# A change to a kernel

A Trainium2 kernel in raw Bass. Each change is traced through the code before it is run; then its result is given, and at the end why.

## The inputs

The reference program's inputs, by name, type and shape:

~~~text
x: float32 [8, 112, 256]
ctx_1024: float32 [8, 375, 256]
mask_Bx1xSxS2_bk1: bool [8, 1, 112, 375]
g_xattn: float32 [1]
g_ffn: float32 [1]
L0_xattn_Wq: float32 [256, 256]
L0_xattn_bq: float32 [256]
L0_xattn_Wk: float32 [256, 256]
L0_xattn_bk: float32 [256]
L0_xattn_Wv: float32 [256, 256]
L0_xattn_bv: float32 [256]
L0_xattn_Wo: float32 [256, 256]
L0_xattn_bo: float32 [256]
L0_ffn_W1: float32 [256, 64]
L0_ffn_b1: float32 [64]
L0_ffn_W2: float32 [64, 8]
L0_ffn_b2: float32 [8]
L0_ffn_Wa: float32 [8, 256, 1024]
L0_ffn_Wb: float32 [8, 1024, 256]
~~~

## The kernel

This version passes the check below. Parts that the changes do not touch are left out, as marked.

~~~python
from contextlib import ExitStack
import concourse.bass as bass
from concourse import mybir
F32 = mybir.dt.float32
F16 = mybir.dt.float16
BF16 = mybir.dt.bfloat16
U8 = mybir.dt.uint8
U32 = mybir.dt.uint32
ALU = mybir.AluOpType
ACT = mybir.ActivationFunctionType
AX = mybir.AxisListType
B, SQ, D, SK = 8, 112, 256, 375
NH, HD = 16, 16
DT = D // 128
KC = 3
CK = SK // KC
PAIRS = NH // 2
COUPLES = PAIRS // 2
HP = PAIRS // 2
QUAD = 4 * SQ
KROW = PAIRS * SK + 8
FF, NZ, RH, TOPK = 1024, 8, 64, 3
# ... lines 23 to 28 stand in the diff
PARTS = 8
NPART = NZ * PARTS
RING = 6
PRING = 5
ROUTES = ((0, B - 3), (B - 3, 3))
VC = HD + 1
ST_BANKS = (2, 3)
O_BANK = 5
MISC_BANKS, TAIL_BANKS = (4, 6, 7), (6, 7)
def parts_at(b, slot):
    at = 0
    for i in range(-1, B):
        for j in range(4):
# ... lines 42 to 44 left out
            at += n
    return range(0)
def there(b):
    return 0 <= b < B
# ... lines 49 to 58 stand in the diff
TAIL = (("X2T", B - 2), ("OT", B - 1), ("ON", B - 1), ("OP", B - 1), ("X2T", B - 1), ("H", 1), ("L", 1), ("W", 1))
FREED = {
    "V0": lambda i: ("v_done", 2 * i + 1), "V1": lambda i: ("v_done", 2 * i + 2), "XT": lambda i: ("xt_done", i + 1),
    "X2T": lambda i: ("pooled_done", i + 1), "BO": lambda i: ("bo_ready", 1), "MX0": lambda i: ("ms_done", 2 * i + 1),
# ... lines 63 to 68 left out
class Spare:
# ... lines 70 to 79 left out
        self.at = {name: i for i, name in enumerate(names)}
        self.names, self.banks = names, banks
    def bank(self, name):
        return self.banks[self.at[name]]
    def full(self, name):
        return self.at[name] + 1
# ... lines 86 to 95 left out
class Steps:
    def __init__(self, eng, sem):
        self.eng, self.sem, self.n = eng, sem, 0
    def link(self, ins):
        ins.then_inc(self.sem, 1)
        self.n += 1
        self.eng.wait_ge(self.sem, self.n)
def need(eng, sem, n):
    if n > 0:
        eng.wait_ge(sem, n)
def flamingo_layer(nc, x, ctx, mask, g_xattn, g_ffn, Wq, bq, Wk, bk, Wv, bv, Wo, bo,
                   W1, b1, W2, b2, Wa, Wb, out):
    with ExitStack() as stack:
        def sb(name, shape, dt=F32):
            return stack.enter_context(nc.sbuf_tensor(name, shape, dt))
        def sem(name):
# ... lines 112 to 117 stand in the diff
        wb = sb("wb", [128, NZ * 2 * FT * D], F16)
        stage = sb("stage", [128, RING, PART])
        wqkvo = sb("wqkvo", [128, 4, DT, D])
# ... lines 121 to 127 left out
        b2_r = sb("b2_r", [B, NZ])
        gates = sb("gates", [128, 2])
# ... lines 130 to 151 stand in the diff
        xr = sb("xr", [SQ, 2, D])
        x2 = sb("x2", [SQ, D])
        rows = sb("rows", [SQ, D])
# ... lines 155 to 166 left out
        nmr2 = sb("nmr2", [SQ, 1])
        pooled = sb("pooled", [128, DT, B])
# ... lines 169 to 189 stand in the diff
        wst3 = wqkvo[:, 0:3, :, :].rearrange("p n t d -> p (n t d)").bitcast(F16)
        wst1 = qbd[:, 0, :, :, :].rearrange("p e j f -> p (e j f)")[:, 0:CHUNK]
        ob = [kst_flat[0:SQ, 2 * FF + 2 * D * i:2 * FF + 2 * D * (i + 1)].bitcast(F32) for i in range(2)]
        rb = [xa[:], kst_flat[0:SQ, 2 * FF + 4 * D:2 * FF + 6 * D].bitcast(F32)]
        hT = stage[:].rearrange("p a f -> p (a f)")[:, 0:2 * FT * SQ].bitcast(F16).rearrange("p (a f) -> p a f", a=2)
# ... lines 195 to 204 stand in the diff
                 "wst_done g1_done gelu_done hthi_done htlo_done g2_done y_done r_loaded0 r_loaded1 x2b_loaded0 x2b_loaded1 out_written0 out_written1").split()
# ... lines 206 to 211 stand in the diff
        out_written = [s["out_written0"], s["out_written1"]]
        part_loaded = [s["part_loaded%d" % i] for i in range(RING // 2)]
        def tile(b, g, c):
            return (b * COUPLES + g) * KC + c
# ... lines 216 to 219 left out
        def spare_bank(name):
            return bank[:, spare.bank(name), :]
        def part_dst(k, hl):
            z, q = k // PARTS, k % PARTS
            t = wa if q < 4 else wb
            at = z * (4 * CHUNK) + hl * (2 * CHUNK) + (q % 4) * PART
            return t[:, at:at + PART]
        def full(eng, name):
            eng.wait_ge(s["misc_full"], spare.full(name))
        block = stack.enter_context(nc.Block())
        @block.sync
        def _(sp):
# ... lines 232 to 252 left out
            def write_k(b, t):
                if there(b):
                    sp.wait_ge(s["klo_done"], b * 2 + t + 1)
                    sp.dma_start(k_scr[b, t, :, :, :, :].rearrange("i a j f -> j i a f"),
                                 k_hl[:, t, :, :]).then_inc(k_written[t], 16)
            def read_q(b, h):
                if there(b):
                    sp.wait_ge(s["q_written"], b * 64 + 64)
                    need(sp, s["pe_st"], tile(b - 2, 2 * h + 2, 0))
                    need(sp, s["dve_max"], s1_no(b - 2, 4 * h + 4, 0))
                    run = PAIRS * SQ
                    for e in range(2):
                        sp.dma_start(qbd[64 * e:64 * e + 64, b % 2, e, HP * h:HP * h + HP, :].rearrange("p j f -> p (j f)"),
                                     bass.AP(q_scr.tensor, (b * DT + e) * (HD * 2 * run) + HP * h * SQ,
                                             [[run, 2 * HD], [0, 2], [1, HP * SQ]])).then_inc(kq_in[b % 2][h], 16)
            def read_k(b, h):
                if there(b):
                    need(sp, s["pe_st"], tile(b - 2, 2 * h + 2, 0))
                    need(sp, s["dve_max"], s1_no(b - 2, 4 * h + 4, 0))
                    for e in range(2):
                        sp.wait_ge(k_written[e], b * 16 + 16)
                        for i in range(2):
# ... lines 275 to 280 stand in the diff
                    sp.dma_start(xr[:, b % 2, :], x[b, :, :]).then_inc(xr_loaded[b % 2], 16)
            def store_r(b):
                if there(b):
                    sp.wait_ge(s["res_done"], b + 1)
                    sp.dma_start(r_scr[b, :, :], xr[:, b % 2, :]).then_inc(s["r_written"], 16)
            def store_x2(b):
                if there(b):
                    sp.wait_ge(s["x2lo_done"], b + 1)
                    sp.dma_start(x2_scr[b, :, :], x2T[:].rearrange("p a f -> p (a f)")).then_inc(s["x2_written"], 16)
            def load_r(b):
                sp.wait_ge(s["r_written"], b * 16 + 16)
                sp.dma_start(rb[b % 2], r_scr[b, :, :]).then_inc(r_loaded[b % 2], 16)
            def load_x2(b):
                sp.wait_ge(s["x2_written"], b * 16 + 16)
                sp.dma_start(x2b[:, b % 2, :], x2_scr[b, :, :]).then_inc(x2b_loaded[b % 2], 16)
            def store_index(g):
                sp.wait_ge(s["idx_done"], g + 1)
                b0, n = ROUTES[g]
                sp.dma_start(idx_row[:, b0 * TOPK:(b0 + n) * TOPK], pidx[g][0:n, 0:TOPK]).then_inc(s["idx_loaded"], 16)
            def store_out(b):
                sp.wait_ge(s["y_done"], b + 1)
                sp.dma_start(out[b, :, :], ob[b % 2]).then_inc(out_written[b % 2], 16)
            load_x(0)
            load_ctx(0)
# ... lines 305 to 321 stand in the diff
                    load_r(0)
# ... lines 323 to 330 stand in the diff
            load_r(1)
            store_x2(B - 2)
# ... lines 333 to 344 left out
            for i in range(2):
                sp.wait_ge(out_written[i], 16 * (B // 2))
        @block.gpsimd
        def _(pool):
            g = nc.gpsimd
            chain = Steps(pool, s["pool_chain"])
# ... lines 351 to 362 left out
            def scale_part(k):
                st = stage[:, k % RING, :]
# ... lines 365 to 369 left out
            def norm(ve_, nm_, rstd_, nmr_, ready, n, signal):
                pool.wait_ge(ready, n)
                chain.link(g.tensor_tensor(rstd_[:, :], ve_[:, :], half[0:SQ, :], ALU.pow))
                g.tensor_tensor(nmr_[:, :], nm_[:, :], rstd_[:, :], ALU.mult).then_inc(signal, 1)
# ... lines 374 to 379 left out
            def add_bo(b):
                if there(b):
                    pool.wait_ge(s["bo_ready"], 1)
                    pool.wait_ge(xr_loaded[b % 2], 16 * (b // 2) + 16)
                    g.tensor_tensor(xr[:, b % 2, :], xr[:, b % 2, :], bo_r[0:SQ, :], ALU.add).then_inc(s["xr_ready"], 1)
            chain.link(g.memset(half[:, :], -0.5))
            chain.link(g.memset(ident[:, :], 0.0))
            g.affine_select(out=ident[:, :], in_=ident[:, :], compare_op=ALU.not_equal, fill=1.0,
                            base=0, pattern=[[-1, 128]], channel_multiplier=1).then_inc(s["ident_ready"], 1)
            norm1(0)
# ... lines 390 to 405 stand in the diff
            g.dma_start(b1_c[:, :], b1.rearrange("(p o) -> p o", o=1), allow_slow_non_contiguous=True).then_inc(s["const_loaded"], 16)
            g.dma_start(b2_r[:, :], bass.AP(b2.tensor, 0, [[0, B], [1, NZ]])).then_inc(s["const_loaded"], 16)
            for b in range(-2, B):
                for slot in range(4):
# ... lines 410 to 426 left out
        def _(act):
# ... lines 428 to 430 left out
            a.dma_start(bk_c[:, :], bk.rearrange("(t p) -> p t", p=128), allow_slow_non_contiguous=True).then_inc(s["bk_loaded"], 16)
            a.dma_start(bq_c[:, :], bq.rearrange("(t p) -> p t", p=128), allow_slow_non_contiguous=True).then_inc(s["bq_loaded"], 16)
            a.dma_start(bv_c[:, :], bv.rearrange("(t p) -> p t", p=128), allow_slow_non_contiguous=True).then_inc(s["bv_loaded"], 16)
            a.dma_start(gates[:, 0:1], bass.AP(g_xattn.tensor, 0, [[0, 128], [1, 1]])).then_inc(s["g_loaded"], 16)
            a.dma_start(gates[:, 1:2], bass.AP(g_ffn.tensor, 0, [[0, 128], [1, 1]])).then_inc(s["g_loaded"], 16)
            a.dma_start(wqkvo[:, 3, :, :], view_w(Wo)).then_inc(s["wo_loaded"], 16)
            def exp_tile(b, g, c):
                if there(b):
# ... lines 439 to 445 stand in the diff
                    if b > 0:
                        full(act, ("OT", b - 1))
                    a.activation(o_sb[:, :], bank[:, O_BANK, 0:QUAD], ACT.Copy).then_inc(s["act_o"], 1)
            def xt_copy(b):
                if there(b):
                    name = ("XT", b)
                    full(act, name)
                    a.activation(tT[:, :], spare_bank(name)[:, 0:DT * SQ], ACT.Copy).then_inc(s["xt_done"], 1)
            def ot_copy(b):
                if there(b):
                    name = ("ON", b)
                    full(act, name)
                    a.activation(tT[:, :], spare_bank(name)[:, 0:DT * SQ], ACT.Copy).then_inc(s["ot_done"], 1)
            def x2_hi(b):
                if there(b):
                    name = ("X2T", b)
                    full(act, name)
                    need(act, s["x2_written"], b * 16)
                    a.activation(x2T[:, 0, :], spare_bank(name)[:, 0:DT * SQ], ACT.Copy).then_inc(s["x2hi_done"], 1)
            def mask_bias(b):
                if there(b):
# ... lines 467 to 473 stand in the diff
                    a.activation(xa[:, :], xa[:, :], ACT.Identity, bias=nmr[:, :], scale=rstd[:, :]).then_inc(s["xn_done"], 1)
            def normed2(b):
                if there(b):
                    act.wait_ge(s["ln2_rstd"], b + 1)
                    need(act, s["res_done"], b)
                    if b > 0:
                        full(act, ("X2T", b - 1))
                    a.activation(x2[:, :], xr[:, b % 2, :], ACT.Identity, bias=nmr2[:, :], scale=rstd2[:, :]).then_inc(s["x2_done"], 1)
            def v_copy(b, half_):
# ... lines 483 to 492 stand in the diff
                act.wait_ge(s["gates_ready"], 1)
                act.wait_ge(s["wo_loaded"], 16)
                wo = wqkvo[:, 3, :, :].rearrange("p t n -> p (t n)")
                a.activation(wo, wo, ACT.Copy, scale=tgate[:, 0:1]).then_inc(s["wo_scaled"], 1)
            def max_copy(b, h):
# ... lines 498 to 511 stand in the diff
                    full(act, name)
                    need(act, s["q_written"], b * 64)
                    for t in range(DT):
                        a.activation(q_hl[:, t, 0, :], spare_bank(name)[:, t * SQ:(t + 1) * SQ], ACT.Identity,
                                     bias=bq_c[:, t:t + 1]).then_inc(s["qhi_done"], 1)
            def k_hi(b, t):
                if there(b):
# ... lines 519 to 521 left out
                    a.activation(k_hl[:, t, 0, :], spare_bank(name)[:, 0:SK], ACT.Identity, bias=bk_c[:, t:t + 1]).then_inc(s["khi_done"], 1)
            def w_hi(k):
                if 0 <= k < NPART:
                    act.wait_ge(s["scaled"], k + 1)
                    a.activation(part_dst(k, 0), stage[:, k % RING, :], ACT.Copy).then_inc(s["hi_done"], 1)
            def route_hidden(g):
# ... lines 528 to 530 left out
                a.activation(h_s[:, 0:n], spare_bank(("H", g))[0:RH, 0:n], ACT.Tanh, bias=b1_c[:, :], scale=1.0 / SQ).then_inc(s["h_act"], 1)
            def route_exp(g):
                n = ROUTES[g][1]
                act.wait_ge(s["nmx_done"], g + 1)
                a.activation(ez[0:n, :], lg[0:n, :], ACT.Exp, bias=nmx[0:n, :], accum_out=zs[0:n, :]).then_inc(s["e_done"], 1)
# ... lines 536 to 538 left out
            a.activation(wq, wq, ACT.Copy, scale=HD ** -0.5).then_inc(s["wq_scaled"], 1)
            for b in range(-2, B):
                n, m, o = b + 1, b + 2, b - 1
                exp_tile(b, 0, 0)
# ... lines 543 to 554 stand in the diff
                exp_tile(b, 1, 0)
                exp_tile(b, 1, 1)
                exp_tile(b, 1, 2)
                if b == -2:
                    act.wait_ge(s["bq_loaded"], 16)
# ... lines 560 to 568 stand in the diff
                    route_exp(0)
                exp_tile(b, 2, 0)
# ... lines 571 to 583 stand in the diff
                if b == -2:
                    tanh_gates()
                if b == B - 2:
                    route_hidden(0)
            def hidden(u):
                act.wait_ge(s["wbc_done"], 1 if u // TOPK < ROUTES[1][0] else 2)
                need(act, s["g2_done"], u - 1)
                for hf in range(2):
# ... lines 592 to 594 left out
                    a.activation(h_w[:, cols], bank[:, 2 * (u % 2) + hf, 0:QUAD], ACT.Gelu_apprx_tanh, scale=1.0 / WSCALE).then_inc(s["gelu_done"], 1)
                    act.wait_ge(s["gelu_done"], 2 * u + hf + 1)
                    a.activation(hT[:, u % 2, cols], h_w[:, cols], ACT.Copy, scale=wbc[:, u:u + 1]).then_inc(s["hthi_done"], 1)
# ... lines 598 to 617 left out
        def _(dve):
            v = nc.vector
            st = Steps(dve, s["dve_step"])
            def row_max(b, p):
# ... lines 622 to 640 stand in the diff
                st.link(v.bn_aggr(mv_[:, :], stat_[:, :]))
                st.link(v.tensor_scalar(nm_[:, :], mv_[:, 0:1], -1.0, None, ALU.mult))
                v.tensor_scalar(ve_[:, :], mv_[:, 1:2], EPS, None, ALU.add).then_inc(ready, 1)
            def ln1_stats(b):
                if there(b):
                    dve.wait_ge(s["x_loaded"], b * 16 + 16)
                    layernorm_stats(xa[:, :], stat, mv, ve, nm, s["ln1_var"])
            def cx_copy(b):
# ... lines 649 to 655 stand in the diff
                    v.scalar_tensor_tensor(out=k_hl[:, t, 1, :], in0=spare_bank(("K%d" % t, b))[:, 0:SK], scalar=bk_c[:, t:t + 1],
                                           in1=k_hl[:, t, 0, :], op0=ALU.add, op1=ALU.subtract).then_inc(s["klo_done"], 1)
            def q_lo(b):
                if there(b):
                    name = ("Q", b)
                    dve.wait_ge(s["qhi_done"], 2 * b + 2)
                    for t in range(DT):
                        ins = v.scalar_tensor_tensor(out=q_hl[:, t, 1, :], in0=spare_bank(name)[:, t * SQ:(t + 1) * SQ], scalar=bq_c[:, t:t + 1],
                                                     in1=q_hl[:, t, 0, :], op0=ALU.add, op1=ALU.subtract)
                    ins.then_inc(s["qlo_done"], 1)
            def o_rows(b):
# ... lines 667 to 677 stand in the diff
                    name = ("OP", b)
                    full(dve, name)
                    dve.wait_ge(s["xr_ready"], b + 1)
                    v.tensor_tensor(xr[:, b % 2, :], spare_bank(name)[0:SQ, 0:D], xr[:, b % 2, :], ALU.add).then_inc(s["yo_done"], 1)
                    dve.wait_ge(s["yo_done"], b + 1)
                    layernorm_stats(xr[:, b % 2, :], stat2, mv2, ve2, nm2, s["ln2_var"])
            def result(b):
                if there(b):
                    dve.wait_ge(s["x2_done"], b + 1)
                    v.scalar_tensor_tensor(out=xr[:, b % 2, :], in0=x2[:, :], scalar=tgate[0:SQ, 1:2], in1=xr[:, b % 2, :], op0=ALU.mult,
                                           op1=ALU.add).then_inc(s["res_done"], 1)
            def x2_lo(b):
                if there(b):
                    dve.wait_ge(s["x2hi_done"], b + 1)
                    src = spare_bank(("X2T", b))[:, 0:DT * SQ]
                    v.tensor_tensor(x2T[:, 1, :], src, x2T[:, 0, :], ALU.subtract).then_inc(s["x2lo_done"], 1)
                    v.tensor_reduce(pooled[:, :, b:b + 1], src.rearrange("p (t f) -> p t f", t=DT), AX.X,
                                    ALU.add).then_inc(s["pooled_done"], 1)
            def route_logits(g):
# ... lines 697 to 701 left out
                v.tensor_scalar(nmx[0:n, :], top[0:n, 0:1], -1.0, None, ALU.mult).then_inc(s["nmx_done"], 1)
            def route_top(g):
                n = ROUTES[g][1]
                dve.wait_ge(s["e_done"], g + 1)
                st.link(v.reciprocal(zr[0:n, :], zs[0:n, :]))
                st.link(v.tensor_scalar(pz[0:n, :], ez[0:n, :], zr[0:n, :], None, ALU.mult))
                st.link(v.max(ptop[0:n, :], pz[0:n, :]))
                v.max_index(pidx[g][0:n, :], ptop[0:n, :], pz[0:n, :]).then_inc(s["idx_done"], 1)
                st.link(v.tensor_reduce(ts[0:n, :], ptop[0:n, 0:TOPK], AX.X, ALU.add))
                st.link(v.reciprocal(tr[0:n, :], ts[0:n, :]))
                st.link(v.tensor_scalar(wz[0:n, :], ptop[0:n, 0:TOPK], tr[0:n, :], None, ALU.mult))
                v.tensor_tensor(wdiag[0:n, 0:n, :], bass.AP(wz, 0, [[TOPK, n], [0, n], [1, TOPK]]),
                                bass.AP(ident, 0, [[128, n], [1, n], [0, TOPK]]), ALU.mult).then_inc(s["wdiag_done"], 1)
            def route_shares(g):
                b0, n = ROUTES[g]
                full(dve, ("W", g))
                v.tensor_copy(wbc[:, b0 * TOPK:(b0 + n) * TOPK], spare_bank(("W", g))[:, 0:n * TOPK]).then_inc(s["wbc_done"], 1)
            v.memset(qbd[:].rearrange("p a e j f -> p (a e j f)"), 0.0).then_inc(s["zeroed"], 1)
# ... lines 720 to 754 stand in the diff
                    dve.wait_ge(s["gates_ready"], 1)
                    full(dve, ("BO", 0))
                    v.scalar_tensor_tensor(out=bo_r[0:SQ, :], in0=bo_r[0:SQ, :], scalar=tgate[0:SQ, 0:1], in1=spare_bank(("BO", 0))[0:SQ, 0:D],
                                           op0=ALU.mult, op1=ALU.add).then_inc(s["bo_ready"], 1)
                    v.tensor_scalar(tf_w[:, :], tgate[:, 1:2], 1.0 / WSCALE, None, ALU.mult).then_inc(s["tfw_done"], 1)
                if b == B - 1:
                    dve.wait_ge(s["tfw_done"], 1)
                    route_shares(0)
            def copy_weights(u):
# ... lines 764 to 767 left out
                v.tensor_copy(wst3, wa[:, bass.ds(e * (4 * CHUNK), 3 * CHUNK)]).then_inc(s["wst_done"], 1)
                v.tensor_copy(wst1, wa[:, bass.ds(e * (4 * CHUNK) + 3 * CHUNK, CHUNK)]).then_inc(s["wst_done"], 1)
# ... lines 770 to 786 left out
            dve.wait_ge(s["pe_st"], tile(B - 1, 0, 0))
# ... lines 788 to 813 left out
        def _(pe):
            T = nc.tensor
            wq_s, wk_s, wv_s, wo_s = (wqkvo[:, n, :, :] for n in range(4))
# ... lines 817 to 821 left out
            def use_full(ins):
                ins.then_inc(s["misc_full"], 1)
            def s1(b, p):
                if there(b):
                    if p % HP == 0:
                        pe.wait_ge(kq_in[b % 2][p // HP], 96 * (b // 2 + 1))
                    for e in range(2):
                        need(pe, s["dve_max"], s1_no(b, p, e) - 1)
                        T.matmul(bank[0:SQ, e, 0:SK], qbd[:, b % 2, e, p, :], kst[:, b % 2, p * SK:(p + 1) * SK],
                                 start=True, stop=True).then_inc(s["pe_s1"], 1)
            def st_tile(b, g, c):
                if there(b):
                    t = tile(b, g, c)
# ... lines 835 to 852 stand in the diff
                    pe.wait_ge(s["act_exp"], tile(b, g, 2) + 1)
                    if g == 0:
# ... lines 855 to 864 stand in the diff
                if t == 0:
                    pe.wait_ge(s["ctx_loaded"], b * 32 + 32)
                for c in range(KC):
                    ins = T.transpose(m[:, c * CK:(c + 1) * CK], ctx_s[:, c, t * 128:(t + 1) * 128], ident[0:CK, 0:CK])
                use_full(ins)
            def k_proj(name, b, t):
                pe.wait_ge(s["wk_loaded"], 16)
                pe.wait_ge(s["cx0_done"], b + 1)
# ... lines 873 to 886 stand in the diff
                pe.wait_ge(s["xn_done"], b + 1)
                m = use(name)
                for t in range(DT):
                    ins = T.transpose(m[:, t * SQ:(t + 1) * SQ], xa[:, t * 128:(t + 1) * 128], ident[0:SQ, 0:SQ])
                use_full(ins)
            def q_proj(name, b):
                pe.wait_ge(s["wq_scaled"], 1)
# ... lines 894 to 900 left out
            def bv_out(name, b):
                pe.wait_ge(s["bv_loaded"], 16)
                pe.wait_ge(s["wo_scaled"], 1)
                m = use(name)
                for t in range(DT):
# ... lines 906 to 916 stand in the diff
                m = use(name)
                for g in range(COUPLES):
                    ins = T.transpose(m[0:SQ, g * 128:(g + 1) * 128], o_sb[:, g * SQ:(g + 1) * SQ], ident[:, :])
# ... lines 920 to 926 left out
            def o_proj(name, b):
                pe.wait_ge(s["wo_scaled"], 1)
# ... lines 929 to 958 left out
            def put(name):
# ... lines 960 to 968 left out
                else:
                    {"XT": x_t, "X2T": x2_t, "BO": bv_out, "Q": q_proj, "OT": o_t, "ON": o_back,
                     "OP": o_proj, "H": route_h, "L": route_l, "W": route_w}[kind](name, i)
            pe.wait_ge(s["ident_ready"], 1)
# ... lines 973 to 985 stand in the diff
            pe.wait_ge(s["idx_loaded"], 16)
# ... lines 987 to 993 left out
            def g1(u):
# ... lines 995 to 997 left out
                if u < 2:
                    pe.wait_ge(s["dve_max"] if u == 0 else s["act_exp"], s1_no(B, 0, 0) if u == 0 else tile(B, 0, 0))
# ... lines 1000 to 1061 left out
~~~

## The check

Each version is built for the chip and then run in the instruction-level simulator with its race detector on. The run must end, and the outputs must be finite and agree with the reference within bounds. A version can fail by a data race, a semaphore race, a deadlock, NaN or inf, wrong values, a read of memory that it has not written, or a refusal by the build. The simulator fills memory that was never written with NaN and refuses most reads of bytes that still belong to an earlier tile.

## Change 1, to the kernel above

~~~diff
--- before.py
+++ after.py
@@ -23,6 +23,9 @@
 FT = FF // 128
 EPS = 1e-5
 MASKED = -1e15
+FLOOR = 1e14
+TINY = 2.0 ** -100
+KQ = SQ + 3
 WSCALE = 64.0
 CHUNK = 1024
 PART = 512
@@ -49,10 +52,10 @@
 def slot_uses(b, slot):
     n, m, o = b + 1, b + 2, b - 1
     every = (
-        (("V0", n), ("XT", m), ("V1", n), ("MX1", b), ("CX0", m), ("CX1", m)),
-        (("Q", m), ("OT", o), ("K0", m), ("K1", m), ("X2T", b - 2)),
-        (("ON", o),),
-        (("MX0", n), ("OP", o)),
+        (("V0", n), ("XT", m), ("V1", n), ("CX0", m), ("CX1", m), ("MX1", b)),
+        (("K0", m), ("K1", m), ("Q", m), ("OT", o), ("X2T", b - 2)),
+        (("MX0", n), ("ON", o)),
+        (("OP", o),),
     )
     more = {(B - 2, 3): ("H", 0), (B - 1, 0): ("L", 0), (B - 1, 2): ("W", 0), (-1, 3): ("BO", 0)}.get((b, slot))
     return [u for u in every[slot] if there(u[1])] + ([more] if more else [])
@@ -112,6 +115,7 @@
             return stack.enter_context(nc.semaphore(name))
         k_scr = nc.dram_tensor("k_scr", [B, DT, HD, 2, PAIRS, SK], F16).ap()
         q_scr = nc.dram_tensor("q_scr", [B, DT, 2, HD, PAIRS, SQ], F16).ap()
+        m_scr = nc.dram_tensor("m_scr", [B, 2, 12, 2, SQ], BF16).ap()
         r_scr = nc.dram_tensor("r_scr", [B, SQ, D], F32).ap()
         x2_scr = nc.dram_tensor("x2_scr", [B, 128, 2 * DT * SQ], F16).ap()
         wa = sb("wa", [128, NZ * 2 * DT * FF], F16)
@@ -130,22 +134,22 @@
         tgate = sb("tgate", [128, 2])
         tf_w = sb("tf_w", [128, 1])
         ident = sb("ident", [128, 128])
-        ident_b = sb("ident_b", [SQ, SQ], BF16)
-        pick = sb("pick", [128, 4, 128], BF16)
+        rq = sb("rq", [KQ, 2, QUAD], BF16)
+        vsc = sb("vsc", [CK + 1, 1])
         half = sb("half", [128, 1])
         one = sb("one", [B, 1])
         ctx_s = sb("ctx_s", [CK, KC, D])
-        ctxT = sb("ctxT", [128, DT, SK])
+        ctxT = sb("ctxT", [128, DT, SK + 1])
         k_hl = sb("k_hl", [128, DT, 2, SK], F16)
         q_hl = sb("q_hl", [128, DT, 2, SQ], F16)
         kst = sb("kst", [128, 2, PAIRS * SK], F16)
         qbd = sb("qbd", [128, 2, 2, PAIRS, SQ], F16)
-        vp = sb("vp", [CK, 2, KC, NH, VC])
-        pT = sb("pT", [CK, PRING, QUAD])
+        vp = sb("vp", [CK + 1, 2, KC, NH, VC])
+        pT = sb("pT", [CK + 1, PRING, QUAD])
         mask_s = sb("mask_s", [SQ, SK], U8)
-        maskb = sb("maskb", [SQ, 2, SK], BF16)
-        ms = sb("ms", [128, COUPLES, SQ], BF16)
-        peaks = sb("peaks", [SQ, COUPLES, 5, 4])
+        maskb = sb("maskb", [KQ, 2, SK], BF16)
+        ms = sb("ms", [12, 2, SQ], BF16)
+        peaks = sb("peaks", [SQ, COUPLES, 4, 4])
         o_sb = sb("o_sb", [128, QUAD])
         xa = sb("xa", [SQ, D])
         tT = sb("tT", [128, DT * SQ])
@@ -169,21 +173,18 @@
         h_s = sb("h_s", [RH, B])
         lg = sb("lg", [B, NZ])
         top = sb("top", [B, NZ])
-        nmx = sb("nmx", [B, 1])
+        few = sb("few", [B, 5])
+        nmx, zs, zr, ts, tr = (few[:, i:i + 1] for i in range(5))
         ez = sb("ez", [B, NZ])
-        zs = sb("zs", [B, 1])
-        zr = sb("zr", [B, 1])
         pz = sb("pz", [B, NZ])
         ptop = sb("ptop", [B, NZ])
         pidx = [sb("pidx0", [B, NZ], U32), sb("pidx1", [B, NZ], U32)]
-        ts = sb("ts", [B, 1])
-        tr = sb("tr", [B, 1])
         wz = sb("wz", [B, TOPK])
         wdiag = sb("wdiag", [B, B, TOPK])
         wbc = sb("wbc", [128, B * TOPK])
         idx_row = sb("idx_row", [1, B * TOPK], U32)
-        TOP, MID, LOW, NEG = (0, 3), 1, 2, 4
-        uppers = peaks[:].rearrange("q g i j -> q (g i j)").bitcast(BF16).rearrange("q (g i j o) -> q g i j o", g=COUPLES, i=5, o=2)
+        TOP, MID, LOW, NEG = 0, 1, 2, 3
+        uppers = peaks[:].rearrange("q g i j -> q (g i j)").bitcast(BF16).rearrange("q (g i j o) -> q g i j o", g=COUPLES, i=4, o=2)
         x2b = ctxT[:].rearrange("p a f -> p (a f)")[:, 0:2 * DT * SQ].bitcast(F16).rearrange("p (a f) -> p a f", a=2)
         kst_flat = kst[:].rearrange("p a f -> p (a f)")
         h_w = kst_flat[:, 0:2 * FT * SQ].bitcast(F32)
@@ -195,10 +196,10 @@
         bank = stack.enter_context(nc.psum_tensor("bank", [128, 8, 512], F32))
         spare = Spare()
         names = ("wk_loaded wq_loaded wv_loaded wo_loaded bk_loaded bq_loaded bv_loaded const_loaded g_loaded "
-                 "ident_ready pick_ready zeroed gates_ready wq_scaled wo_scaled bo_ready tfw_done x_loaded ctx_loaded mask_loaded xr_loaded0 xr_loaded1 "
+                 "ident_ready rq_ready ones_ready zeroed gates_ready wq_scaled wo_scaled bo_ready tfw_done x_loaded ctx_loaded mask_loaded xr_loaded0 xr_loaded1 "
                  "k_written0 k_written1 q_written kq_in00 kq_in01 kq_in10 kq_in11 r_written x2_written "
                  "part_loaded0 part_loaded1 part_loaded2 scaled hi_done lo_done "
-                 "pe_s1 pe_st pe_pv misc_full dve_max act_exp act_o parts_done ms_done xr_ready "
+                 "pe_s1 pe_st pe_pv misc_full dve_max act_exp act_o parts_done ms_done m_written rq_in0 rq_in1 xr_ready "
                  "v_done xt_done pooled_done cx0_done cx1_done qhi_done qlo_done khi_done klo_done on_done ot_done yo_done "
                  "mask_ready ln1_var ln1_rstd xn_done ln2_var ln2_rstd x2_done x2hi_done x2lo_done res_done pool_chain dve_step "
                  "h_act lg_done nmx_done e_done idx_done wdiag_done wbc_done idx_loaded "
@@ -206,6 +207,7 @@
         s = {n: sem(n) for n in names}
         k_written = [s["k_written0"], s["k_written1"]]
         kq_in = [[s["kq_in00"], s["kq_in01"]], [s["kq_in10"], s["kq_in11"]]]
+        rq_in = [s["rq_in0"], s["rq_in1"]]
         xr_loaded = [s["xr_loaded0"], s["xr_loaded1"]]
         r_loaded = [s["r_loaded0"], s["r_loaded1"]]
         x2b_loaded = [s["x2b_loaded0"], s["x2b_loaded1"]]
@@ -275,6 +277,16 @@
                             sp.dma_start(kst[64 * e + 32 * i:64 * e + 32 * i + 32, b % 2, HP * h * SK:HP * (h + 1) * SK],
                                          bass.AP(k_scr.tensor, (b * DT + e) * (HD * 2 * PAIRS * SK) + HP * h * SK,
                                                  [[PAIRS * SK, HD * 2], [1, HP * SK]])).then_inc(kq_in[b % 2][h], 16)
+            def write_max(b, h):
+                if there(b):
+                    sp.wait_ge(s["ms_done"], 2 * b + h + 1)
+                    sp.dma_start(m_scr[b, h, :, :, :], ms[:, :, :]).then_inc(s["m_written"], 16)
+            def move_max(b, g):
+                if there(b):
+                    sp.wait_ge(s["m_written"], 16 * (2 * b + g // 2 + 1))
+                    need(sp, s["pe_st"], tile(b, g, 0) - KC)
+                    sp.dma_start(rq[SQ:KQ, g % 2, :].rearrange("c (j q) -> c j q", j=4),
+                                 m_scr[b, g // 2, :, g % 2, :].rearrange("(c j) q -> c j q", j=4)).then_inc(rq_in[g % 2], 16)
             def load_xr(b):
                 if there(b):
                     need(sp, s["r_written"], b * 16 - 16)
@@ -305,17 +317,22 @@
             sp.dma_start(wqkvo[:, 2, :, :], view_w(Wv)).then_inc(s["wv_loaded"], 16)
             for b in range(-2, B):
                 n, m, o = b + 1, b + 2, b - 1
+                move_max(b, 1)
                 read_q(n, 1)
                 read_k(n, 1)
                 load_xr(o)
                 load_mask(m)
                 load_x(m + 1)
+                write_max(b, 1)
                 load_ctx(m + 1)
+                move_max(b, 2)
+                write_k(m, 0)
+                write_k(m, 1)
+                move_max(b, 3)
                 write_q(m)
                 store_r(b - 2)
-                write_k(m, 0)
-                write_k(m, 1)
                 store_x2(b - 2)
+                write_max(n, 0)
                 if b == B - 1:
                     store_index(0)
                     sp.wait_ge(s["xt_done"], B)
@@ -323,8 +340,9 @@
                     sp.wait_ge(s["misc_full"], spare.full(("V1", B - 1)))
                     load_x2(0)
                     load_x2(1)
+                read_k(m, 0)
                 read_q(m, 0)
-                read_k(m, 0)
+                move_max(n, 0)
             load_xr(B - 1)
             store_r(B - 2)
             sp.wait_ge(s["pe_st"], tile(B, 0, 0))
@@ -390,16 +408,16 @@
             for k in range(0, RING, 2):
                 load_parts(k)
             pool.wait_ge(s["ident_ready"], 1)
-            chain.link(g.tensor_copy(ident_b[:, :], ident[0:SQ, 0:SQ]))
+            g.tensor_copy(rq[0:SQ, :, :].rearrange("p i (j f) -> p (i j) f", f=SQ),
+                          bass.AP(ident, 0, [[128, SQ], [0, 8], [1, SQ]])).then_inc(s["rq_ready"], 1)
             chain.link(g.memset(one[:, :], 1.0))
-            chain.link(g.memset(ms[:].rearrange("p a f -> p (a f)"), 0.0))
-            chain.link(g.memset(pick[:].rearrange("p a f -> p (a f)"), 0.0))
-            for c in range(3):
-                ins = g.affine_select(out=pick[:, :, :], in_=pick[:, :, :], compare_op=ALU.not_equal, fill=1.0,
-                                      base=-4 * c, pattern=[[-1, 4], [0, 128]], channel_multiplier=1)
-                if c < 2:
-                    chain.link(ins)
-            ins.then_inc(s["pick_ready"], 1)
+            chain.link(g.memset(vsc[:, :], 1.0))
+            g.affine_select(out=vsc[:, :], in_=vsc[:, :], compare_op=ALU.not_equal, fill=TINY,
+                            base=-CK, pattern=[[0, 1]], channel_multiplier=1).then_inc(s["ones_ready"], 1)
+            pool.wait_ge(s["zeroed"], 5)
+            sums = vp[:, :, KC - 1, :, HD]
+            g.affine_select(out=sums, in_=sums, compare_op=ALU.not_equal, fill=SK * TINY,
+                            base=-CK, pattern=[[0, 2], [0, NH]], channel_multiplier=1).then_inc(s["ones_ready"], 1)
             g.dma_start(bo_r[:, :], bass.AP(bo.tensor, 0, [[0, 128], [1, D]])).then_inc(s["const_loaded"], 16)
             g.dma_start(w1_s[:, :, :], W1.rearrange("(t p) n -> p t n", p=128)).then_inc(s["const_loaded"], 16)
             g.dma_start(w2_s[:, :], W2).then_inc(s["const_loaded"], 16)
@@ -439,7 +457,9 @@
                     t = tile(b, g, c)
                     act.wait_ge(s["pe_st"], t + 1)
                     need(act, s["pe_pv"], (t - PRING) // KC + 1)
-                    a.activation(pT[:, t % PRING, :], bank[0:CK, ST_BANKS[t % len(ST_BANKS)], 0:QUAD], ACT.Exp).then_inc(s["act_exp"], 1)
+                    if t == 0:
+                        act.wait_ge(s["zeroed"], 5)
+                    a.activation(pT[0:CK, t % PRING, :], bank[0:CK, ST_BANKS[t % len(ST_BANKS)], 0:QUAD], ACT.Exp).then_inc(s["act_exp"], 1)
             def o_copy(b):
                 if there(b):
                     act.wait_ge(s["pe_pv"], b * COUPLES + COUPLES)
@@ -467,7 +487,9 @@
                     act.wait_ge(s["mask_loaded"], b * 16 + 16)
                     need(act, s["dve_max"], s1_no(b - 1, 0, 0))
                     need(act, s["pe_st"], tile(b - 1, 0, 0))
-                    a.activation(maskb[:, b % 2, 0:SK], mask_s[:, :], ACT.Copy, scale=MASKED).then_inc(s["mask_ready"], 1)
+                    if b == 0:
+                        act.wait_ge(s["zeroed"], 5)
+                    a.activation(maskb[0:SQ, b % 2, 0:SK], mask_s[:, :], ACT.Copy, scale=MASKED).then_inc(s["mask_ready"], 1)
             def normed(b):
                 if there(b):
                     act.wait_ge(s["ln1_rstd"], b + 1)
@@ -483,10 +505,13 @@
                 if there(b):
                     name = ("V%d" % half_, b)
                     full(act, name)
-                    c, n = ((0, 2), (2, 1))[half_]
+                    c, n, rows_ = ((0, 2, CK), (2, 1, CK + 1))[half_]
                     at = (b % 2) * (KC * NH * VC) + c * (NH * VC)
-                    a.activation(bass.AP(vp, at, [[2 * KC * NH * VC, CK], [VC, n * NH], [1, HD]]),
-                                 spare_bank(name)[0:CK, 0:n * D].rearrange("p (h i) -> p h i", i=HD), ACT.Copy).then_inc(s["v_done"], 1)
+                    if b == 0:
+                        act.wait_ge(s["ones_ready"], 2)
+                    a.activation(bass.AP(vp, at, [[2 * KC * NH * VC, rows_], [VC, n * NH], [1, HD]]),
+                                 spare_bank(name)[0:rows_, 0:n * D].rearrange("p (h i) -> p h i", i=HD), ACT.Copy,
+                                 scale=vsc[0:rows_, :]).then_inc(s["v_done"], 1)
             def tanh_gates():
                 act.wait_ge(s["g_loaded"], 32)
                 a.activation(tgate[:, :], gates[:, :], ACT.Tanh).then_inc(s["gates_ready"], 1)
@@ -498,14 +523,14 @@
                 if there(b):
                     name = ("MX%d" % h, b)
                     full(act, name)
-                    need(act, s["pe_st"], tile(b - 1, 2 * h + 2, 0))
-                    a.activation(ms[0:12, 2 * h:2 * h + 2, :].rearrange("r c q -> r (c q)"),
+                    need(act, s["m_written"], 16 * (2 * b + h))
+                    a.activation(ms[0:12, :, :].rearrange("r c q -> r (c q)"),
                                  spare_bank(name).bitcast(BF16)[0:12, 0:2 * SQ], ACT.Copy).then_inc(s["ms_done"], 1)
             def cx_copy(b):
                 if there(b):
                     name = ("CX0", b)
                     full(act, name)
-                    a.activation(ctxT[:, 0, :], spare_bank(name)[:, 0:SK], ACT.Copy).then_inc(s["cx0_done"], 1)
+                    a.activation(ctxT[:, 0, 0:SK], spare_bank(name)[:, 0:SK], ACT.Copy, accum_out=ctxT[:, 0, SK:SK + 1]).then_inc(s["cx0_done"], 1)
             def q_hi(b):
                 if there(b):
                     name = ("Q", b)
@@ -543,12 +568,11 @@
                 exp_tile(b, 0, 1)
                 o_copy(o)
                 exp_tile(b, 0, 2)
-                mask_bias(n)
                 v_copy(n, 0)
                 xt_copy(m)
                 v_copy(n, 1)
+                cx_copy(m)
                 max_copy(b, 1)
-                cx_copy(m)
                 for k in parts_at(b, 0):
                     w_hi(k)
                 normed2(b - 2)
@@ -560,9 +584,9 @@
                     a.activation(bq_c[:, :], bq_c[:, :], ACT.Copy, scale=HD ** -0.5).then_inc(s["wq_scaled"], 1)
                     act.wait_ge(s["wq_scaled"], 2)
                     act.wait_ge(s["bk_loaded"], 16)
-                q_hi(m)
                 k_hi(m, 0)
                 k_hi(m, 1)
+                q_hi(m)
                 for k in parts_at(b, 1):
                     w_hi(k)
                 if b == B - 1:
@@ -571,13 +595,14 @@
                 exp_tile(b, 2, 1)
                 exp_tile(b, 2, 2)
                 x2_hi(b - 2)
+                max_copy(n, 0)
                 ot_copy(o)
                 for k in parts_at(b, 2):
                     w_hi(k)
                 exp_tile(b, 3, 0)
                 exp_tile(b, 3, 1)
                 exp_tile(b, 3, 2)
-                max_copy(n, 0)
+                mask_bias(m)
                 for k in parts_at(b, 3):
                     w_hi(k)
                 normed(m + 1)
@@ -622,19 +647,21 @@
                 if there(b):
                     if p == 0:
                         dve.wait_ge(s["mask_ready"], b + 1)
+                    if p % HP == 0 and b > 0:
+                        full(dve, ("MX%d" % (p // HP), b - 1))
                     for e in range(2):
                         dve.wait_ge(s["pe_s1"], s1_no(b, p, e) + 1)
-                        v.tensor_tensor_reduce(out=bank[0:SQ, e, 0:SK], in0=bank[0:SQ, e, 0:SK], in1=maskb[:, b % 2, 0:SK],
-                                               scale=-1.0, scalar=3.0e38, op0=ALU.add, op1=ALU.min,
-                                               accum_out=peaks[:, p // 2, TOP[b % 2], p % 2 * 2 + e:p % 2 * 2 + e + 1]).then_inc(s["dve_max"], 1)
+                        v.tensor_tensor_reduce(out=bank[0:SQ, e, 0:SK], in0=bank[0:SQ, e, 0:SK], in1=maskb[0:SQ, b % 2, 0:SK],
+                                               scale=-1.0, scalar=FLOOR, op0=ALU.add, op1=ALU.min,
+                                               accum_out=peaks[:, p // 2, TOP, p % 2 * 2 + e:p % 2 * 2 + e + 1]).then_inc(s["dve_max"], 1)
             def less_upper(to, of, g):
                 st.link(v.tensor_reduce(peaks[:, g:g + 2, NEG, :], uppers[:, g:g + 2, of, :, 1:2], AX.X, ALU.add, negate=True))
-                return v.tensor_reduce(peaks[:, g:g + 2, to, :], bass.AP(peaks, (g * 5 + of) * 4, [[COUPLES * 20, SQ], [20, 2], [1, 4], [(NEG - of) * 4, 2]]),
+                return v.tensor_reduce(peaks[:, g:g + 2, to, :], bass.AP(peaks, (g * 4 + of) * 4, [[COUPLES * 16, SQ], [16, 2], [1, 4], [(NEG - of) * 4, 2]]),
                                        AX.X, ALU.add)
             def split_max(b, h):
                 if there(b):
                     dve.wait_ge(s["dve_max"], s1_no(b, 4 * h + 4, 0))
-                    st.link(less_upper(MID, TOP[b % 2], 2 * h))
+                    st.link(less_upper(MID, TOP, 2 * h))
                     less_upper(LOW, MID, 2 * h).then_inc(s["parts_done"], 1)
             def layernorm_stats(src, stat_, mv_, ve_, nm_, ready):
                 st.link(v.bn_stats(stat_[:, :], src))
@@ -649,7 +676,11 @@
                 if there(b):
                     name = ("CX1", b)
                     full(dve, name)
-                    v.tensor_copy(ctxT[:, 1, :], spare_bank(name)[:, 0:SK]).then_inc(s["cx1_done"], 1)
+                    if b == 0:
+                        dve.wait_ge(s["ident_ready"], 1)
+                    src = spare_bank(name)[:, 0:SK]
+                    v.tensor_tensor_reduce(out=ctxT[:, 1, 0:SK], in0=src, in1=bass.AP(half, 0, [[1, 128], [0, SK]]), scale=-2.0, scalar=0.0, op0=ALU.mult, op1=ALU.add,
+                                           accum_out=ctxT[:, 1, SK:SK + 1]).then_inc(s["cx1_done"], 1)
             def k_lo(b, t):
                 if there(b):
                     dve.wait_ge(s["khi_done"], b * 2 + t + 1)
@@ -667,11 +698,12 @@
                 if there(b):
                     name = ("OT", b)
                     full(dve, name)
+                    dve.wait_ge(s["parts_done"], min(2 * b + 5, 2 * B))
                     src = spare_bank(name)[0:SQ, :].rearrange("q (g j i) -> q g j i", j=4, i=32)
                     st.link(v.reciprocal(peaks[:, :, NEG, :].rearrange("q g (j o) -> q g j o", o=1), src[:, :, :, HD:HD + 1]))
                     ins = v.tensor_tensor(bass.AP(rows, 0, [[D, SQ], [2 * HD, COUPLES], [HD, 2], [D // 2, 2], [1, HD]]),
                                           src.rearrange("q g (a e) i -> q g a e i", e=2)[:, :, :, :, 0:HD],
-                                          bass.AP(peaks, NEG * 4, [[COUPLES * 20, SQ], [20, COUPLES], [2, 2], [1, 2], [0, HD]]), ALU.mult)
+                                          bass.AP(peaks, NEG * 4, [[COUPLES * 16, SQ], [16, COUPLES], [2, 2], [1, 2], [0, HD]]), ALU.mult)
                     ins.then_inc(s["on_done"], 1)
             def residual(b):
                 if there(b):
@@ -720,35 +752,36 @@
             v.memset(vp[:].rearrange("p a c h i -> p (a c h i)"), 1.0).then_inc(s["zeroed"], 1)
             v.memset(bank[:, O_BANK, :], 0.0).then_inc(s["zeroed"], 1)
             ln1_stats(0)
-            dve.wait_ge(s["zeroed"], 3)
+            v.memset(maskb[96:KQ, :, :], 1.0).then_inc(s["zeroed"], 1)
+            v.memset(pT[96:CK + 1, :, :], 1.0).then_inc(s["zeroed"], 1)
+            dve.wait_ge(s["zeroed"], 5)
             for b in range(-2, B):
                 n, m, o = b + 1, b + 2, b - 1
-                row_max(b, 6)
-                row_max(b, 7)
-                split_max(b, 1)
+                row_max(n, 0)
+                row_max(n, 1)
                 cx_copy(m)
                 if b == B - 1:
                     route_logits(0)
-                row_max(n, 0)
-                row_max(n, 1)
-                if b == -2:
-                    dve.wait_ge(s["wq_scaled"], 2)
-                q_lo(m)
-                o_rows(o)
-                if b == -2:
-                    dve.wait_ge(s["bk_loaded"], 16)
-                k_lo(m, 0)
-                result(b - 2)
-                k_lo(m, 1)
-                if b == B - 1:
-                    route_top(0)
                 row_max(n, 2)
                 row_max(n, 3)
                 split_max(n, 0)
+                if b == -2:
+                    dve.wait_ge(s["wq_scaled"], 2)
+                    dve.wait_ge(s["bk_loaded"], 16)
+                k_lo(m, 0)
+                k_lo(m, 1)
+                q_lo(m)
+                o_rows(o)
+                result(b - 2)
+                if b == B - 1:
+                    route_top(0)
+                row_max(n, 4)
+                row_max(n, 5)
                 x2_lo(b - 2)
                 ln1_stats(m + 1)
-                row_max(n, 4)
-                row_max(n, 5)
+                row_max(n, 6)
+                row_max(n, 7)
+                split_max(n, 1)
                 residual(o)
                 if b == -1:
                     dve.wait_ge(s["const_loaded"], 80)
@@ -835,18 +868,14 @@
                     need(pe, s["act_exp"], t - len(ST_BANKS) + 1)
                     o = bank[:, ST_BANKS[t % len(ST_BANKS)], 0:QUAD]
                     w = 128 if c < KC - 1 else CK
-                    T.matmul(o[0:w, :].rearrange("k (j q) -> k j q", j=4), maskb[:, b % 2, c * CK:c * CK + w],
-                             bass.AP(ident_b, 0, [[SQ, SQ], [0, 4], [1, SQ]]), start=True, stop=False)
+                    if c == 0:
+                        pe.wait_ge(rq_in[g % 2], 16 * (2 * b + g // 2 + 1))
+                    T.matmul(o[0:w, :], maskb[0:KQ, b % 2, c * CK:c * CK + w], rq[0:KQ, g % 2, :], start=True, stop=False)
                     for i in range(2):
                         p = 2 * g + i
-                        T.matmul(o[0:w, i * 2 * SQ:(i + 1) * 2 * SQ].rearrange("k (e q) -> k e q", e=2),
-                                 kst[:, b % 2, p * SK + c * CK:p * SK + c * CK + w], qbd[:, b % 2, :, p, :],
-                                 start=False, stop=False)
-                    if c == 0:
-                        pe.wait_ge(s["ms_done"], 2 * b + g // 2 + 1)
-                    for j in range(4):
-                        ins = T.matmul(o[0:w, j * SQ:(j + 1) * SQ], pick[:, j, 0:w], ms[:, g, :],
-                                       start=False, stop=(j == 3))
+                        ins = T.matmul(o[0:w, i * 2 * SQ:(i + 1) * 2 * SQ].rearrange("k (e q) -> k e q", e=2),
+                                       kst[:, b % 2, p * SK + c * CK:p * SK + c * CK + w], qbd[:, b % 2, :, p, :],
+                                       start=False, stop=(i == 1))
                     ins.then_inc(s["pe_st"], 1)
             def pv(b, g):
                 if there(b):
@@ -855,10 +884,11 @@
                         pe.wait_ge(s["v_done"], 2 * b + 2)
                         need(pe, s["act_o"], b)
                     for c in range(KC):
+                        k = CK + (c == KC - 1)
                         for j in range(4):
                             h = (j % 2) * PAIRS + 2 * g + j // 2
-                            ins = T.matmul(bank[32 * j:32 * j + VC, O_BANK, g * SQ:(g + 1) * SQ], vp[:, b % 2, c, h, :],
-                                           pT[:, tile(b, g, c) % PRING, j * SQ:(j + 1) * SQ], start=(c == 0), stop=(c == KC - 1))
+                            ins = T.matmul(bank[32 * j:32 * j + VC, O_BANK, g * SQ:(g + 1) * SQ], vp[0:k, b % 2, c, h, :],
+                                           pT[0:k, tile(b, g, c) % PRING, j * SQ:(j + 1) * SQ], start=(c == 0), stop=(c == KC - 1))
                     ins.then_inc(s["pe_pv"], 1)
             def ctx_t(name, b, t):
                 m = use(name)
@@ -873,14 +903,15 @@
                 pe.wait_ge(s["cx1_done"], b + 1)
                 m = use(name)
                 for kt in range(DT):
-                    ins = T.matmul(m[:, 0:SK], wk_s[:, kt, t * 128:(t + 1) * 128], ctxT[:, kt, :], start=(kt == 0), stop=(kt == DT - 1))
+                    ins = T.matmul(m[:, 0:SK], wk_s[:, kt, t * 128:(t + 1) * 128], ctxT[:, kt, 0:SK], start=(kt == 0), stop=(kt == DT - 1))
                 use_full(ins)
             def v_proj(name, b, half_):
                 pe.wait_ge(s["wv_loaded"], 16)
                 m = use(name)
                 for c in ((0, 1), (2,))[half_]:
+                    k = CK + (c == KC - 1)
                     for kt in range(DT):
-                        ins = T.matmul(m[0:CK, (c % 2) * D:(c % 2 + 1) * D], ctxT[:, kt, c * CK:(c + 1) * CK], wv_s[:, kt, :],
+                        ins = T.matmul(m[0:k, (c % 2) * D:(c % 2 + 1) * D], ctxT[:, kt, c * CK:c * CK + k], wv_s[:, kt, :],
                                        start=(kt == 0), stop=(kt == DT - 1))
                 use_full(ins)
             def x_t(name, b):
@@ -906,11 +937,11 @@
                     ins = T.matmul(m[0:SQ, 0:D], bass.AP(bv_c, t, [[DT, 128], [0, SQ]]), wo_s[:, t, :], start=(t == 0), stop=(t == DT - 1))
                 use_full(ins)
             def max_t(name, b, h):
-                pe.wait_ge(s["pick_ready"], 1)
+                pe.wait_ge(s["rq_ready"], 1)
                 pe.wait_ge(s["parts_done"], 2 * b + h + 1)
                 m = use(name).bitcast(BF16)
                 for i in range(2):
-                    ins = T.transpose(m[0:12, i * SQ:(i + 1) * SQ], uppers[:, 2 * h + i, b % 2:b % 2 + 3, :, 1].rearrange("q c j -> q (c j)"), ident_b[:, :])
+                    ins = T.transpose(m[0:12, i * SQ:(i + 1) * SQ], uppers[:, 2 * h + i, 0:3, :, 1].rearrange("q c j -> q (c j)"), rq[0:SQ, 0, 0:SQ])
                 use_full(ins)
             def o_t(name, b):
                 pe.wait_ge(s["act_o"], b + 1)
@@ -973,13 +1004,12 @@
             pe.wait_ge(s["zeroed"], 3)
             for b in range(-2, B):
                 for slot in range(4):
-                    n, p = (b, 6) if slot == 0 else (b + 1, 2 * slot - 2)
                     st_tile(b, slot, 0)
-                    s1(n, p)
+                    s1(b + 1, 2 * slot)
                     st_tile(b, slot, 1)
                     pv(b if slot else b - 1, (slot - 1) % COUPLES)
                     st_tile(b, slot, 2)
-                    s1(n, p + 1)
+                    s1(b + 1, 2 * slot + 1)
                     for name in slot_uses(b, slot):
                         put(name)
             pv(B - 1, COUPLES - 1)
~~~

### Trace

1. The hunks in order.
 - Constants `FLOOR`, `TINY`, `KQ`=115.
 - `slot_uses`: new order of the spare-bank users.
 - `m_scr` in DRAM. `rq` and `vsc` replace `ident_b` and `pick`; `ctxT`, `vp`, `pT`, `maskb` grow by a column or by rows; `ms` and `peaks` shrink; `few` holds five columns.
 - Semaphores `rq_ready`, `ones_ready`, `m_written`, `rq_in0/1`.
 - SP: `write_max`, `move_max`, new order.
 - Pool: fills `rq`, `vsc` and the `vp` sum column.
 - ACT: `v_copy` scale, `accum_out`, `max_copy` wait, `mask_bias(m)` at the end.
 - DVE: floor, waits on MX, `cx_copy` as a reduce, two memsets, new order.
 - PE: one K=115 matmul replaces mask plus `pick`; `pv` and `v_proj` use 126 rows; `s1` is rescheduled.

2. Values of a score tile. `rq[0:112]` holds eight copies of the identity. Rows 112..114 hold the three bf16 parts of the negated maximum, one row per part, 448 columns in (j q) order. `maskb[112:115]` is 1.0, so the K=115 product is the mask bias plus the three parts. The two following matmuls add Q·K, and `stop=(i == 1)` ends each half. The first matmul covers all 448 columns with `start=True`, so the later ones accumulate on set bits.

3. Layout of the maximum. The transpose takes `uppers[:, 2*h+i, 0:3, :, 1]`; in bf16, c steps 8 and j steps 2, which merge into 12 rows r=4c+j. `ms[r, i, q]` goes to `m_scr[b,h,r,i,q]`, and `move_max` reads `[:, g % 2, :]` as (c j) into 3 partitions of j q. This agrees with `rq`. With `NEG`=3 and 16 words per couple, `(g * 4 + of) * 4` and `(NEG - of) * 4` hit the right words.

4. Fully masked rows. Does the floor give NaN? The peak is 1e14, every logit is about -9e14 and every exp is 0. `pT` row 125 is 1.0 and `vp` row 125 is TINY·ΣV with sum 375·TINY. The quotient is the mean of V. The reciprocal is near 3e27, which is finite. For other rows the addition is near 2^-91 and vanishes. ΣV comes from `ctxT[:, kt, 375]`, read by `c * CK:c * CK + k` = 250:376. DVE computes src·(-0.5)·(-2)=src with its sum, ACT sums through `accum_out`. The ordinary values stay intact.

5. Who writes the new bytes? `maskb[96:115]` and `pT[96:126]` are set by DVE as increments 4 and 5 of `zeroed`. ACT waits for 5 before the first `maskb` write and the first exp, so the overlap on rows 96..111 and 96..124 is ordered. PE reaches row 125 through `act_exp`. `vp` is set to 1.0, Pool waits for `zeroed` 5, and the first `v_copy` waits for `ones_ready` 2, which orders `vsc` and the sum column for PE through `v_done`. `half` is ready before `ident_ready`, which `cx_copy(0)` awaits. `rq` is awaited in `max_t`, ahead of any score tile. Memset starts at partition 96 with 19 and 30 rows stay in the last quadrant.

6. Operand rules. `cx_copy` on DVE has one PSUM input and one SBUF input. Pool touches only SBUF. `v_copy` has a [P,1] scale. DMA to partitions 112..114 steps partitions in dim 0 only. `m_scr` rows are 224 B contiguous. The Trainium skill's SBUF page asks just that of dim 0.

7. `ms` has one buffer. Can `max_copy` overwrite bytes in flight? It waits for `16 * (2 * b + h)`, the full count of all earlier writes. The page on DMA says only the full count means landed; each write waits on its own `ms_done`, so no two share `m_written` in flight.

8. `rq` slot reuse. For g the previous user is g-2, whose last tile is tile(b,g,0)-4, so the count needed is tile(b,g,0)-3, exactly `- KC`. For (b,0) this is the end of (b-1,2). PE waits `16 * (2 * b + g // 2 + 1)`: b=0 gives 16,16,32,32; b=7, g=3 gives 256. The next move follows PE's wait on the last, so the increments do not mix.

9. `peaks` now has one TOP. Can `row_max(n,0)` overwrite values not transposed? It waits `full(dve, ("MX0", b-1))` with b=n, and pair 4 waits for MX1. MX0(b) is in slot 2 of the iteration before, MX1(b) in slot 0 of this one, and pair 4 is in slot 2, so the wait is met. MID and LOW follow the same gates. NEG: `o_rows(o)` waits 2o+5=2n+1, the `split_max(n,0)` just issued; at o=B-2 the min gives 16, already reached. `split_max(n,1)` comes after pair 7 of slot 3, which PE issues after ON(o) waited for `on_done`; the read is ordered.

10. `maskb` reuse. `mask_bias(m)` overwrites the half of batch b. It needs `dve_max` for all of b and `pe_st` tile(b+1,0,0), all met after `exp_tile(b,3,2)`. Batch 0 is written in iteration -2 and first read in -1.

11. Spare banks, taken as three in rotation (the body of `Spare` is left out). Steady order: V0 XT V1 CX0 CX1 MX1, K0 K1 Q OT X2T, MX0 ON, OP. MX1 waits for V1's copy, Q for `max_copy(b,1)`, OT for K0, X2T for K1, MX0 for Q, ON for OT, OP for X2T, the next V0 for MX0, V1 for OP's `residual`. ACT takes V0 XT V1 CX0 MX1, then K0 K1 Q, then X2T MX0 ON; DVE takes CX1, K0 K1 Q OT, X2T, OP. Each agrees with PE's order. `ctxT` is rewritten only after CX0, which follows V1(n) on PE.

12. SP order for a cycle. In iteration b: `move_max(b,1)` needs the tiles of b-1. `write_max(b,1)` needs slot 0 work. `move_max(b,2)` needs g=0 tiles. `write_k` needs slot 1, whose rq and h=0 inputs are issued. `move_max(b,3)` needs g=1 tiles, and `write_q` slot 1. `store_x2(b-2)` needs `x2_lo` behind pairs 4 and 5 of slot 2, whose `move_max(b,2)` and h=1 loads are issued. `write_max(n,0)` needs `max_copy(n,0)` in slot 2. `move_max(n,0)` needs g=2 tiles. Nothing needs a later SP entry. First trip: `max_copy(0,0)` comes at b=-1, with `move_max(0,0)` in the same iteration, before PE's tile 0. Last trip: n=8 and m=9 entries drop out; `store_index(0)` needs `route_top(0)`, which now stands ahead of no blocked entry.

13. Space. With rounding to 32 B: -224 -1024 +1792 +32 (`vsc`) +0 (`ctxT`) -64 -448 -128 (`few`) = -64; without rounding, +44 bytes. The total cannot be formed, as buffers are left out. The growth is small.

14. No fault was found. The riskiest new access is the DMA into `rq` rows 112..114 read by the opening matmul. It is closed by `pe.wait_ge(rq_in[g % 2], ...)` and, for reuse, `tile(b, g, 0) - KC`. What remains is the unseen waits and the tight SBUF total. The forecast is a pass.

Verdict before the run: it passes the check (chance of passing: 82 in 100).

### Result

The version passed the check. It also gave the right result on a Trainium2 chip.

## Why change 1 passed

A near version failed with a data race:

~~~text
RaceCondition: Single-core race (core 0)
WRITE(peaks) without proper synchronization with prior op READ(peaks) which is DVE instruction #434, but this WRITE is only synchronized with DVE instructions through #433.
Prior Instruction I-2728 : DVE TensorReduce wait:S[dve_step]>=89 out=[dt.float32@peaks_set+8:[[64, 112], [16, 2], [1, 4]]] in=[dt.float32@peaks_set+4:[[64, 112], [16, 2], [1, 4], [8, 2]]] op=AluOpType.add axis=AxisListType.X  update:S[parts_done]++1
Current Instruction I-2730 : DVE Reciprocal wait:S[misc_full]>=99 out=[dt.float32@peaks_set+12:[[64, 112], [16, 4], [1, 4]]] in=[dt.float32@bank_set+3600:[[4096, 112], [32, 16]]]  update:S[dve_step]++1
~~~

From that version to this one:

~~~diff
--- before.py
+++ after.py
@@ -699,4 +699,5 @@
                     name = ("OT", b)
                     full(dve, name)
+                    dve.wait_ge(s["parts_done"], min(2 * b + 5, 2 * B))
                     src = spare_bank(name)[0:SQ, :].rearrange("q (g j i) -> q g j i", j=4, i=32)
                     st.link(v.reciprocal(peaks[:, :, NEG, :].rearrange("q g (j o) -> q g j o", o=1), src[:, :, :, HD:HD + 1]))
~~~

The easiest place to break is the `NEG` column of `peaks`. The second `tensor_reduce` in `less_upper` reads it, and `v.reciprocal` in `o_rows` then overwrites it.

The change moves `split_max(n, 0)` ahead of `o_rows(o)` on DVE. Its last reduce is not linked through `st`; it only increments `parts_done`. Once `K0(m)` has dropped out, as for the reported `misc_full>=99`, the wait on `OT` does not cover it: the bank of `OT` was then last held by `V0`, which ACT frees, and `MX0(n)`, whose `max_t` waits for that count, is put in slot 2, after `OT` in slot 1.

In the kernel before the change, the nearest earlier split was `split_max(b, 1)`. `MX1(b)` in slot 0 waited for its `parts_done` before `OT`, so `full(dve, name)` ordered it.

The near version lacks `dve.wait_ge(s["parts_done"], min(2 * b + 5, 2 * B))`. Its message names I-2728, a reduce writing +8 (`LOW`) and reading +4 and +12 (`MID`, `NEG`), then I-2730, the reciprocal writing +12 with only `misc_full>=99`. It was synchronized through #433, not #434.

With b=o and n=o+2, the split just issued brings `parts_done` to 2n+1=2o+5, so the added wait is exact. The near version on a chip: not run.

The trace in hindsight. Step 9 decided it: "`o_rows(o)` waits 2o+5=2n+1, the `split_max(n,0)` just issued". The recount agrees, and at o=6 the minimum gives 16, reached by `split_max(7, 1)`. One clause of step 2 is loose: only the matmul for i=1, on columns 224 to 447, carries `stop=True`, and the one on columns 0 to 223 carries none. The result shows that this did no harm. Step 14 ranks the `rq` DMA as riskiest; the near run shows that the `NEG` overwrite is an exposed place that a single wait closes. Step 11 rests on the left-out body of `Spare`, and step 9's ON wait for `on_done` on left-out lines. The result settles step 13's open space total and the unseen waits for this version."}

To carry over. When reordering moves an instruction that reads a scratch column ahead of another on the same engine that overwrites it, check that a wait or an explicit drain between the two covers that reader's completion, directly or indirectly, and do not count on the wait which used to cover it indirectly.
